# Shared row semaphores for the first MoE's gathers and the second MoE's scatters, with four scatters in flight

A Trainium2 kernel in raw Bass, reviewed for correctness before it was run.

## The reference

~~~python
import numpy as np
import jax
import jax.numpy as jnp
def _softmax(x, axis=-1):
    return jax.nn.softmax(x, axis=axis)
def _gelu(x):
    return jax.nn.gelu(x, approximate=True)
def _silu(x):
    return jax.nn.silu(x)
def _sigmoid(x):
    return jax.nn.sigmoid(x)
def _layernorm(x, axis=-1, eps=1e-05):
    m = jnp.mean(x, axis=axis, keepdims=True)
    v = jnp.var(x, axis=axis, keepdims=True)
    return (x - m) / jnp.sqrt(v + eps)
def _scatter_add(tgt, idx, src, axis=0):
    return tgt.at[idx].add(src)
def _segment_sum(src, seg, n):
    return jax.ops.segment_sum(src, seg, n)
kernel_name = 'mk_hybrid_d1_jaxref_r8_1c411d'
def setup_inputs(seed: int=0):
    np.random.seed(seed)
    _w = jnp.asarray
    def _L0_attn_a_setup():
        import jax, jax.numpy as jnp
        import numpy as np
        EPS = 1e-12
        def _l2norm(t):
            n = jnp.linalg.norm(t, axis=-1, keepdims=True)
            return t / jnp.maximum(n, EPS)
        key = jax.random.key(seed)
        kx, kq, kk, kv = jax.random.split(key, 4)
        B, N, D = (8, 512, 128)
        s = 1.0 / np.sqrt(D)
        return {'x': jax.random.normal(kx, (B, N, D), dtype=jnp.float32), 'W_q': jax.random.normal(kq, (D, D), dtype=jnp.float32) * s, 'W_k': jax.random.normal(kk, (D, D), dtype=jnp.float32) * s, 'W_v': jax.random.normal(kv, (D, D), dtype=jnp.float32) * s}
    _L0_attn_a_in = _L0_attn_a_setup()
    def _L0_attn_b_setup():
        import jax, jax.numpy as jnp
        import numpy as np
        DIM = 128
        N_HEADS = 16
        HEAD_DIM = DIM // N_HEADS
        SCALE = HEAD_DIM ** (-0.5)
        key = jax.random.key(seed)
        ks = jax.random.split(key, 5)
        x = jax.random.normal(ks[0], (4, 256, DIM), dtype=jnp.float32)
        bound = 1.0 / np.sqrt(DIM)
        qkv_w = jax.random.uniform(ks[1], (3 * DIM, DIM), minval=-bound, maxval=bound, dtype=jnp.float32)
        qkv_b = jax.random.uniform(ks[2], (3 * DIM,), minval=-bound, maxval=bound, dtype=jnp.float32)
        out_w = jax.random.uniform(ks[3], (DIM, DIM), minval=-bound, maxval=bound, dtype=jnp.float32)
        out_b = jax.random.uniform(ks[4], (DIM,), minval=-bound, maxval=bound, dtype=jnp.float32)
        return {'x': x, 'qkv_w': qkv_w, 'qkv_b': qkv_b, 'out_w': out_w, 'out_b': out_b}
    _L0_attn_b_in = _L0_attn_b_setup()
    def _L0_ffn_setup():
        import jax, jax.numpy as jnp
        import numpy as np
        TOP_K = 2
        def _mlp(x, w1, b1, w2, b2):
            h = jax.nn.gelu(jnp.einsum('bsd,di->bsi', x, w1) + b1)
            return jnp.einsum('bsi,id->bsd', h, w2) + b2
        key = jax.random.key(seed)
        ks = jax.random.split(key, 8)
        B, S, D, I, E = (2, 256, 128, 512, 8)
        s_in = 1.0 / np.sqrt(D)
        s_mid = 1.0 / np.sqrt(I)
        return {'x': jax.random.normal(ks[0], (B, S, D), jnp.float32), 'gate_w': jax.random.normal(ks[1], (D, E), jnp.float32) * s_in, 'gate_b': jnp.zeros((E,), jnp.float32), 'sh_w1': jax.random.normal(ks[2], (D, I), jnp.float32) * s_in, 'sh_b1': jnp.zeros((I,), jnp.float32), 'sh_w2': jax.random.normal(ks[3], (I, D), jnp.float32) * s_mid, 'sh_b2': jnp.zeros((D,), jnp.float32), 'ew1': jax.random.normal(ks[4], (E, D, I), jnp.float32) * s_in, 'eb1': jnp.zeros((E, I), jnp.float32), 'ew2': jax.random.normal(ks[5], (E, I, D), jnp.float32) * s_mid, 'eb2': jnp.zeros((E, D), jnp.float32)}
    _L0_ffn_in = _L0_ffn_setup()
    _d = {'L0_attn_a_x': _L0_attn_a_in['x'], 'L0_attn_a_W_q': _L0_attn_a_in['W_q'], 'L0_attn_a_W_k': _L0_attn_a_in['W_k'], 'L0_attn_a_W_v': _L0_attn_a_in['W_v'], 'L0_attn_b_qkv_w': _L0_attn_b_in['qkv_w'], 'L0_attn_b_qkv_b': _L0_attn_b_in['qkv_b'], 'L0_attn_b_out_w': _L0_attn_b_in['out_w'], 'L0_attn_b_out_b': _L0_attn_b_in['out_b'], 'L0_ffn_gate_w': _L0_ffn_in['gate_w'], 'L0_ffn_gate_b': _L0_ffn_in['gate_b'], 'L0_ffn_sh_w1': _L0_ffn_in['sh_w1'], 'L0_ffn_sh_b1': _L0_ffn_in['sh_b1'], 'L0_ffn_sh_w2': _L0_ffn_in['sh_w2'], 'L0_ffn_sh_b2': _L0_ffn_in['sh_b2'], 'L0_ffn_ew1': _L0_ffn_in['ew1'], 'L0_ffn_eb1': _L0_ffn_in['eb1'], 'L0_ffn_ew2': _L0_ffn_in['ew2'], 'L0_ffn_eb2': _L0_ffn_in['eb2']}
    _x0 = _d['L0_attn_a_x']
    _d['L0_attn_a_x'] = jax.random.normal(jax.random.fold_in(jax.random.key(seed), 1), (16, 256, 128), dtype=_x0.dtype)
    del _x0
    return _d
def reference(L0_attn_a_x, L0_attn_a_W_q, L0_attn_a_W_k, L0_attn_a_W_v, L0_attn_b_qkv_w, L0_attn_b_qkv_b, L0_attn_b_out_w, L0_attn_b_out_b, L0_ffn_gate_w, L0_ffn_gate_b, L0_ffn_sh_w1, L0_ffn_sh_b1, L0_ffn_sh_w2, L0_ffn_sh_b2, L0_ffn_ew1, L0_ffn_eb1, L0_ffn_ew2, L0_ffn_eb2):
    def _L0_attn_a_ref(x, W_q, W_k, W_v):
        import jax, jax.numpy as jnp
        import numpy as np
        EPS = 1e-12
        def _l2norm(t):
            n = jnp.linalg.norm(t, axis=-1, keepdims=True)
            return t / jnp.maximum(n, EPS)
        Q = _l2norm(jnp.einsum('bnd,ed->bne', x, W_q))
        K = _l2norm(jnp.einsum('bnd,ed->bne', x, W_k))
        V = jnp.einsum('bnd,ed->bne', x, W_v)
        C = x.shape[1]
        global_feat = jnp.sum(K * V, axis=1, keepdims=True) / C
        return Q * global_feat
    def _L0_attn_b_ref(x, qkv_w, qkv_b, out_w, out_b):
        import jax, jax.numpy as jnp
        import numpy as np
        DIM = 128
        N_HEADS = 16
        HEAD_DIM = DIM // N_HEADS
        SCALE = HEAD_DIM ** (-0.5)
        b, n, dim = x.shape
        qkv = x @ qkv_w.T + qkv_b
        qkv = qkv.reshape(b, n, 3, N_HEADS, HEAD_DIM)
        qkv = jnp.transpose(qkv, (2, 0, 3, 1, 4))
        q, k, v = (qkv[0], qkv[1], qkv[2])
        attn = jnp.einsum('bhqd,bhkd->bhqk', q, k) * SCALE
        attn = jax.nn.softmax(attn, axis=-1)
        out = jnp.einsum('bhqk,bhkd->bhqd', attn, v)
        out = jnp.transpose(out, (0, 2, 1, 3)).reshape(b, n, dim)
        return out @ out_w.T + out_b
    def _L0_ffn_ref(x, gate_w, gate_b, sh_w1, sh_b1, sh_w2, sh_b2, ew1, eb1, ew2, eb2):
        import jax, jax.numpy as jnp
        import numpy as np
        TOP_K = 2
        def _mlp(x, w1, b1, w2, b2):
            h = jax.nn.gelu(jnp.einsum('bsd,di->bsi', x, w1) + b1)
            return jnp.einsum('bsi,id->bsd', h, w2) + b2
        E = ew1.shape[0]
        router_probs = jax.nn.softmax(jnp.einsum('bsd,de->bse', x, gate_w) + gate_b, axis=-1)
        expert_values, expert_indices = jax.lax.top_k(router_probs, k=TOP_K)
        expert_values = expert_values / (jnp.sum(expert_values, axis=-1, keepdims=True) + 1e-09)
        h = jax.nn.gelu(jnp.einsum('bsd,edi->bsei', x, ew1) + eb1)
        all_outputs = jnp.einsum('bsei,eid->bsed', h, ew2) + eb2
        one_hot = jax.nn.one_hot(expert_indices, E, dtype=x.dtype)
        weights_E = (one_hot * expert_values[..., None]).sum(axis=2)
        moe_out = jnp.einsum('bse,bsed->bsd', weights_E, all_outputs)
        return x + _mlp(x, sh_w1, sh_b1, sh_w2, sh_b2) + moe_out
    x = L0_attn_a_x
    x = x + _L0_attn_a_ref(_layernorm(x, axis=-1), L0_attn_a_W_q, L0_attn_a_W_k, L0_attn_a_W_v)
    x = x + _L0_ffn_ref(_layernorm(x, axis=-1), L0_ffn_gate_w, L0_ffn_gate_b, L0_ffn_sh_w1, L0_ffn_sh_b1, L0_ffn_sh_w2, L0_ffn_sh_b2, L0_ffn_ew1, L0_ffn_eb1, L0_ffn_ew2, L0_ffn_eb2)
    x = x + _L0_attn_b_ref(_layernorm(x, axis=-1), L0_attn_b_qkv_w, L0_attn_b_qkv_b, L0_attn_b_out_w, L0_attn_b_out_b)
    x = x + _L0_ffn_ref(_layernorm(x, axis=-1), L0_ffn_gate_w, L0_ffn_gate_b, L0_ffn_sh_w1, L0_ffn_sh_b1, L0_ffn_sh_w2, L0_ffn_sh_b2, L0_ffn_ew1, L0_ffn_eb1, L0_ffn_ew2, L0_ffn_eb2)
    return x
_drawn_inputs = setup_inputs
def setup_inputs(seed=0):
    import zlib
    import numpy as np
    out = dict(_drawn_inputs(seed))
    spreads = {'L0_ffn_gate_b': (0.0, 0.1),
     'L0_ffn_sh_b1': (0.0, 0.1),
     'L0_ffn_sh_b2': (0.0, 0.1),
     'L0_ffn_eb1': (0.0, 0.1),
     'L0_ffn_eb2': (0.0, 0.1)}
    factors = {'L0_attn_a_W_q': 26.22,
     'L0_attn_a_W_k': 27.651,
     'L0_attn_a_W_v': 27.262,
     'L0_attn_b_qkv_b': 3.123}
    for name, (base, spread) in spreads.items():
        noise = np.random.default_rng([zlib.crc32(name.encode()), seed]).standard_normal(out[name].shape)
        drawn = base * np.exp(spread * noise) if base else spread * noise
        out[name] = jnp.asarray(drawn.astype(out[name].dtype))
    for name, factor in factors.items():
        out[name] = (out[name] * factor).astype(out[name].dtype)
    return out
~~~

## The kernel before

This version passed the check below.

Parts that the change does not touch are left out, as marked.

~~~python
from contextlib import ExitStack
import concourse.bass as bass
from concourse import mybir
F32 = mybir.dt.float32
F16 = mybir.dt.float16
I32 = mybir.dt.int32
ALU = mybir.AluOpType
ACT = mybir.ActivationFunctionType
AX_X = mybir.AxisListType.X
ds = bass.ds
def build(nc, x, W_q, W_k, W_v, qkv_w, qkv_b, out_w, out_b, gate_w, gate_b, sh_w1, sh_b1, sh_w2,
          sh_b2, ew1, eb1, ew2, eb2, out):
    NBATCH, SEQ, D = x.shape
    P = 128
    T = NBATCH * SEQ // P
    CB = SEQ // P
    E, _, I = ew1.shape
    NE = E + 1
    CH = I // P
    TOPK = 2
    BT = 2
    BR = BT * P
    NBLK = (TOPK * T * P + E * (BR - 1)) // BR
    LOOPED = (NBLK - 3) // 4
    REST = NBLK - 4 * LOOPED
    NT = NBLK * BT
    NS = T // BT
    AHEAD = (10, 10)
    RW = 2 * D + 2 * E
    ER = T * P + BR
    NO_ROW = 1 << 20
    FAR = 1e30
    GC = 4
    NC = T // GC
    NG = 4
    GT, GB = T // NG, NBATCH // NG
    PARTS = ((0, 2 * GT), (2 * GT, GT), (3 * GT, GT))
    STORES = ((0, 4), (4, 4), (8, 4), (12, 2), (14, 2))
    NEXT = ((0, 2), (2, 2), (4, 4), (8, 8), (16, 8), (24, 8))
    NHEAD, HD = 16, D // 16
    HG = NHEAD // 4
    assert (D, CB, HD) == (128, 2, 8) and REST == 3 and NS % 4 == 0 and GB == 4
    XS = 8.0
    WS = 64.0
    PS = XS * WS
    KX = 16384.0
    RND = 12582912.0
    def mid(n):
        return (n - 1) / (2.0 * n)
    MIDDLE = T * P // 2
    assert MIDDLE <= 2048
    B2 = 0
    BG = B2 + D
    BV = BG + E
    BO = BV + D
    BN = BO + D
    ctx = ExitStack()
    with ctx:
        def sb(name, shape, dt):
            return ctx.enter_context(nc.sbuf_tensor(name, shape, dt))
        def sem(name):
            return ctx.enter_context(nc.semaphore(name))
        xres = sb("xres", [P, T, D], F32)
        xn = sb("xn", [P, T, D], F32)
        hl = sb("hl", [P, T, RW], F16)
        xT = sb("xT", [P, T, 2 * P], F16)
        w1s = sb("w1s", [P, NE, 2, I], F16)
# ... lines 68 to 121 left out
        xg = sb("xg", [P, 4, 2 * BR], F16)
        yst = sb("yst", [P, 4, BT, D], F32)
        gy = sb("gy", [P, 4, 4, D], F32)
        didx = sb("didx", [P, 4, BT], I32)
        prob = sb("prob", [P, T, E], F32)
        slot_f = sb("slot_f", [P, TOPK, 2 * GT], F32)
# ... lines 128 to 153 left out
        ps = ctx.enter_context(nc.psum_tensor("ps", [P, 8, 512], F32))
        rows_dram = nc.dram_tensor("rows0", [T * P, 2 * D], F16, kind="Internal").ap()
        y_dram = nc.dram_tensor("ysorted0", [NT * P, D], F32, kind="Internal").ap()
        region_dram = nc.dram_tensor("rows1", [E * ER + BR, RW], F16, kind="Internal").ap()
        ytok_dram = nc.dram_tensor("ytok1", [TOPK * T * P, D], F32, kind="Internal").ap()
        erow = gy[:, :, :, :].rearrange("p v u d -> p (v u d)").bitcast(F16)[:, 0:4 * BT * RW].rearrange(
            "p (v t n) -> p v t n", v=4, t=BT)
        shifted = onerow[:, :, :, :, :].rearrange("p u c k n -> p (u c k n)").bitcast(F32)[:, 0:T * E].rearrange(
            "p (t e) -> p t e", t=T)
        bdone = onerow[:, :, :, :, :].rearrange("p u c k n -> p (u c k n)").bitcast(F32)[
            :, T * E:T * E + NBLK * E].rearrange("p (n e) -> p n e", n=NBLK)
        hl_dest = hl[:, :, :].rearrange("p t n -> p (t n)").bitcast(I32).rearrange(
            "p (t n) -> p t n", t=T)[:, :, D:D + E]
        erow_dest = gy[:, :, :, :].rearrange("p v u d -> p (v u d)").bitcast(I32)[:, 0:2 * BT * RW].rearrange(
            "p (v t n) -> p v t n", v=4, t=BT)[:, :, :, D:D + E]
        pad_dest = pad[:, :].bitcast(I32)[:, D:D + E]
        glog = cum[:, :, :].rearrange("p e t -> p (e t)")[:, 0:3 * GT * E].rearrange("p (t e) -> p t e", e=E)
# ... lines 171 to 208 left out
        for at, n, b in ((B2, D, sh_b2), (BV, D, qkv_b[2 * D:3 * D]), (BO, D, out_b), (BG, E, gate_b)):
            rows = min(P, n)
            BIASES.append((at, n, rows, col, b.rearrange("(p c) -> p c", p=rows)))
            col += n // rows
        NBIAS = col
        x_in = [sem(f"x_in{g}") for g in range(NG)]
# ... lines 215 to 256 left out
        class Post:
            merge = sem("p_merge")
            var = sem("p_var")
            std = sem("p_std")
            rstd = sem("p_rstd")
            norm = sem("p_norm")
            hi = sem("p_hi")
            lo = sem("p_lo")
            added = sem("p_added")
            turned = sem("p_turned")
            xT = sem("p_xT")
            logits = sem("p_logits")
            gate = sem("p_gate")
            shifted = sem("p_shifted")
            exp = sem("p_exp")
            mask = sem("p_mask")
            rank = sem("p_rank")
            ranked = sem("p_ranked")
            slot = sem("p_slot")
            step = sem("p_step")
            summed = sem("p_summed")
            table = sem("p_table")
            padded = sem("p_padded")
            sent = sem("p_sent")
            load = [sem(f"p_load{v}") for v in range(4)]
            didx = sem("p_didx")
            y_in = [sem(f"p_y_in{v}") for v in range(4)]
        class Mix:
            qkv = sem("a_qkv")
            qv = sem("a_qv")
            ssq = sem("a_ssq")
            std = sem("a_std")
            clamped = sem("a_clamped")
            rnorm = sem("a_rnorm")
            kv = sem("a_kv")
            mean = sem("a_mean")
            qg = sem("a_qg")
            done = sem("a_done")
        class Moe:
            def __init__(self, r):
                self.ahead = AHEAD[r]
                if r == 0:
                    self.logits = sem("m0_logits")
                    self.shifted = sem("m0_shifted")
                    self.exp = sem("m0_exp")
                    self.step = sem("m0_step")
                    self.mask = sem("m0_mask")
                    self.rank = sem("m0_rank")
                    self.onehot = sem("m0_onehot")
                    self.inblk = sem("m0_inblk")
                    self.numbered = sem("m0_numbered")
                    self.index = sem("m0_index")
                    self.tok = sem("m0_tok")
                    self.rows_out = sem("m0_rows_out")
                    self.gath = [sem(f"m0_gath{u}") for u in range(4)]
                    self.ygath = [sem(f"m0_ygath{u}") for u in range(4)]
                self.up = sem(f"m{r}_up")
                self.gelu = sem(f"m{r}_gelu")
                self.hi = sem(f"m{r}_hi")
                self.split = sem(f"m{r}_split")
                self.down = sem(f"m{r}_down")
                self.y = sem(f"m{r}_y")
                self.turn = sem(f"m{r}_turn")
                self.xg = sem(f"m{r}_xg")
                self.y_out = [sem(f"m{r}_y_out{u}") for u in range(4)]
                self.half = sem(f"m{r}_half")
                self.last = sem(f"m{r}_last")
        VBATCH = (NBATCH - 7, NBATCH - 5, NBATCH - 3, NBATCH - 1)
        SBATCH = [b for b in range(NBATCH) if b not in VBATCH]
        def copied(r, b):
            if b in VBATCH:
                return Ln.xTv, len(VBATCH) * r + VBATCH.index(b) + 1
            return Ln.xT, len(SBATCH) * r + SBATCH.index(b) + 1
        moe = [Moe(r) for r in range(2)]
        class Att:
            zeroed = sem("t_zeroed")
            full = sem("t_full")
            hi = sem("t_hi")
            qk = sem("t_qk")
            band = sem("t_band")
            stack = sem("t_stack")
            v = sem("t_v")
            score = sem("t_score")
            mx = sem("t_mx")
            neghi = sem("t_neghi")
            neg = sem("t_neg")
            q2 = sem("t_q2")
            scoreT = sem("t_scoreT")
            prob = sem("t_prob")
            pv = sem("t_pv")
            oT = sem("t_oT")
            rsum = sem("t_rsum")
            attn = sem("t_attn")
            ahi = sem("t_ahi")
            alo = sem("t_alo")
            done = sem("t_done")
        AT = {"back0": 1, "turn": 2, "maxima1": 2, "QK": 4, "values": 5, "back1": 6, "Q0": 7, "Q1": 9, "attn": 9,
              "maxima0": 10, "K0": 12, "out": 12, "K1": 14}
        ORDER = tuple(AT)
        POSTS = {7: {6: ("P", 0), 11: ("P", 1)}, 8: {6: ("P", 2), 11: ("P", 3)},
                 11: {0: ("P", 4), 6: ("P", 5), 8: ("P", 6), 11: ("P", 7), 13: ("gate", 7)}, 12: {8: ("rank", 0)},
                 14: {6: ("P", 8), 8: ("P", 9), 11: ("P", 10), 12: ("P", 11), 15: ("gate", 11)}, 15: {9: ("rank", 1)}}
        VARS = {5: 0, 9: 1, 13: 2}
        STACKS = {"Q0": (0, 0), "Q1": (0, 1), "K0": (1, 0), "K1": (1, 1)}
        BANDS = {7: ("Q0", 0), 8: ("Q0", 1), 9: ("Q1", 2), 10: ("Q1", 3), 12: ("K0", 1), 13: ("K0", 0), 14: ("K1", 3),
                 15: ("K1", 2)}
        FILLS = 3
# ... lines 364 to 379 left out
        class Body:
            def __init__(self, b, at, names, before, group=None, split=None):
                posts = {x: s for s, x in POSTS.get(b, {}).items()}
                def ended(name):
# ... lines 384 to 399 left out
        LAST = NBATCH - 1
        def attention(start, body, end):
# ... lines 402 to 410 left out
            second = ["values"] + stacks[:-1] + ["maxima0", "K1"]
            start(Body(-2, 0, stacks, FILLS * [None]),
                  Body(-1, len(stacks), second, last_fills(-2, stacks)))
            at, before = len(stacks) + len(second), second
            for b in range(NBATCH):
                output, ahead, project = b > 0, b < LAST, b < LAST - 1
                kinds = names(b, output, ahead, project, project)
                group = b // GB + 3 if b % GB == 1 and b < LAST - 2 else None
                split = sum(t <= CB * (b + 2) for t, _ in NEXT)
                body(b, b % 2, Body(b, at, kinds, last_fills(b - 1, before), group, split), output, ahead, project)
                at, before = at + len(kinds), kinds
            end(Body(LAST + 1, at, ["back0", "back1", "attn", "out"], last_fills(LAST, before)), LAST)
        block = ctx.enter_context(nc.Block())
        HB = [ps[:, 2 + 2 * u:4 + 2 * u, :].rearrange("p b n -> p (b n)") for u in range(2)]
        YB = [ps[:, 6 + u, 0:BT * D].rearrange("p (k d) -> p k d", k=BT) for u in range(2)]
        TB = [ps[:, u, :].bitcast(F16) for u in range(2)]
        LB = [ps[:, 4 + u, :].bitcast(F16) for u in range(4)]
        IDX = ps[:, 0, T * E:T * E + NT]
        GATE = ps[:, 0, 0:T * E]
        RANK = ps[:, 1, 0:E * T]
        TOT = ps[:, 1, E * T:2 * E * T]
# ... lines 432 to 442 left out
        def pads():
            return pad[:, :].unsqueeze(1).to_broadcast([P, BT, RW])
        def turn_of(m, n):
            return n if n < m.ahead else NBLK + n
# ... lines 447 to 449 left out
        def _(sp):
# ... lines 451 to 458 left out
            sp.dma_start(b1nat[E * CH:NE * CH, :], sh_b1.rearrange("(c p) -> c p", p=P)).then_inc(wnat_in, 16)
            for at, n, rows, c, b in BIASES:
                sp.dma_start(bnat[0:rows, c:c + n // rows], b).then_inc(bias_in, 16)
            for j in range(2):
                sp.dma_start(qkb[:, j:j + 1], qkv_b[j * D:(j + 1) * D].rearrange("(p c) -> p c", p=P))\
# ... lines 464 to 478 left out
            sp.wait_ge(bias_lo, 1)
            for at, n, rows, c, b in BIASES:
                for r, half in ((0, bhi), (1, blo)):
                    sp.dma_start(bt[r:r + 1, at:at + n], half[0:rows, c:c + n // rows]).then_inc(bias_rows, 16)
            sp.wait_ge(ewt_used, E - 1)
            expert(E, 0, sh_w1, sh_w2.rearrange("(c p) d -> p c d", p=P))
            sp.wait_ge(const_made, 2)
            sp.dma_start(block_rows(E * ER), pads()).then_inc(Post.padded, 16)
            def store_rows():
                m, l = moe[0], Ln
                rows = rows_dram.rearrange("(t p) n -> p t n", p=P)
                for g in range(NG):
                    sp.wait_ge(l.lo, NG + g + 1)
                    sp.dma_start(group(rows, g), group(hl, g)[:, :, 0:2 * D]).then_inc(m.rows_out, 16)
                ys = y_dram.rearrange("(n k p) d -> p n k d", p=P, k=BT)
                def store(n, u):
                    sp.wait_ge(m.y, 2 + m.ahead + n + 1)
                    sp.dma_start(ys[:, ds(n, 1), :, :], yst[:, u:u + 1, :, :]).then_inc(m.y_out[u], 16)
                with sp.Fori(0, LOOPED) as i:
                    for u in range(4):
                        store(4 * i + u, u)
                for u in range(REST):
                    store(4 * LOOPED + u, u)
            def registers(tile, n, k, most):
                return nc.values_load_multi_w_load_instructions(
                    tile[0:1, ds(n, k)], engines=[mybir.EngineType.SP], min_val=0, max_val=most,
                    skip_runtime_bounds_check_because="VectorE kept it within 0 and that")[1]
            def load_blocks():
                sp.wait_ge(Post.table, 1)
                ends = registers(pad_i, 0, E, E * ER - BR)
                for x in range(E):
                    sp.dma_start(block_rows(ends[x]), pads()).then_inc(Post.padded, 16)
                sp.wait_ge(Post.padded, 16 * (E + 1))
                sp.wait_ge(Post.sent, 16 * TOPK * T)
                def fetch(n, v, row):
                    if not (isinstance(n, int) and n < 4):
                        sp.wait_ge(moe[1].turn, n - 3)
                        sp.wait_ge(Post.didx, n - 3)
                    sp.dma_start(erow[:, v, :, :], block_rows(row)).then_inc(Post.load[v], 16)
                rows = registers(brow_i, 0, 4, E * ER)
                for v in range(4):
                    fetch(v, v, rows[v])
                with sp.Fori(1, LOOPED) as i:
                    rows = registers(brow_i, 4 * i, 4, E * ER)
                    for v in range(4):
                        fetch(4 * i + v, v, rows[v])
                rows = registers(brow_i, 4 * LOOPED, REST, E * ER)
                for v in range(REST):
                    fetch(4 * LOOPED + v, v, rows[v])
            def load_results():
                m = moe[1]
                for u in range(4):
                    sp.wait_ge(m.y_out[u], 16 * BT * len(range(u, NBLK, 4)))
                ys = ytok_dram.rearrange("(k p t) d -> k p t d", k=TOPK, p=P)
                for f in range(NC):
# ... lines 534 to 541 left out
            for first, n in STORES:
                sp.wait_ge(moe[1].last, CB * (first + n))
                sp.dma_start(od[:, ds(first, n), :], xrows[:, ds(first, n), :]).then_inc(stored, 16)
            sp.wait_ge(stored, 16 * len(STORES))
        @block.gpsimd
        def _(pool):
# ... lines 548 to 610 left out
            pool.memset(place16[:, :, :, :], 0.0)
            link(pool.memset(vx[:, :, :, :, :], 0.0))
            pool.memset(vx[:, :, :, :, HD:HD + 1], 1.0)
            for j, halves in ((0, (0, 0, 1)), (1, (0, 1, 0))):
                for rep, h in enumerate(halves):
                    last = pool.tensor_copy(
                        place16[:, j, h, :].rearrange("p (h s) -> p h s", s=32)[:, :, rep * HD:(rep + 1) * HD],
                        ident16[:, :].rearrange("p (h d) -> p h d", d=HD))
            last.then_inc(slots_made, 1)
            def moe_rows():
                m = moe[0]
                for u in range(4):
                    pool.sem_inc(m.y_out[u], 16)
                pool.wait_ge(m.tok, 1)
                def fetch_rows(f):
                    if f >= 4:
                        pool.wait_ge(m.turn, f - 3)
                    for t in range(BT):
                        n = BT * f + t
                        pool.indirect_dma_start(grow[:, BT * (f % 4) + t, :], None, rows_dram,
                                                bass.IndirectOffsetOnAxis(ap=tok_i[:, n:n + 1], axis=0))\
                            .then_inc(m.gath[f % 4], 16)
                pool.wait_ge(m.rows_out, 16 * NG)
                for f in range(NBLK):
                    fetch_rows(f)
                for u in range(4):
                    pool.wait_ge(m.y_out[u], 16 * (len(range(u, NBLK, 4)) + 1))
            def fetch_y(f):
                for c in range(CB):
                    for k in range(TOPK):
                        t = CB * f + c
                        pool.indirect_dma_start(gy[:, f % 4, TOPK * c + k, :], None, y_dram,
                                                bass.IndirectOffsetOnAxis(ap=slot_i[:, k, t:t + 1], axis=0))\
                            .then_inc(moe[0].ygath[f % 4], 16)
            def combine(f):
                link(pool.tensor_tensor(two(xres, f), two(xres, f), two(xn, f), ALU.add))
                pool.wait_ge(moe[0].ygath[f % 4], 64 * (f // 4 + 1))
                y = gy[:, f % 4, :, :].rearrange("p (c k) d -> p c k d", k=TOPK)
                w = wtop[:, :, CB * f:CB * (f + 1)].rearrange("p k c -> p c k").unsqueeze(3)
                link(pool.tensor_tensor(y, y, w.to_broadcast([P, CB, TOPK, D]), ALU.mult))
                link(pool.tensor_tensor(y[:, :, 0, :], y[:, :, 0, :], y[:, :, 1, :], ALU.add))
                pool.tensor_tensor(two(xres, f), two(xres, f), y[:, :, 0, :], ALU.add).then_inc(Next.combined, 1)
            def root(t, n):
# ... lines 654 to 659 left out
            def next_rows(g):
# ... lines 661 to 669 left out
                pool.wait_ge(Next.hi, g + 1)
                h = next_group(hl, g)
                pool.tensor_tensor(h[:, :, D:2 * D], xnb, h[:, :, 0:D], ALU.subtract).then_inc(Next.lo, 1)
            def post_rows(g):
# ... lines 674 to 679 left out
            def post_lo(g):
                pool.wait_ge(Post.hi, g + 1)
                h = group(hl, g)
                pool.tensor_tensor(h[:, :, D:2 * D], group(xn, g), h[:, :, 0:D], ALU.subtract).then_inc(Post.lo, 1)
            def over(ap, axis, n):
# ... lines 685 to 695 left out
                link(pool.tensor_tensor(half[:, :, 0:4], half[:, :, 0:4], half[:, :, 4:8], ALU.add))
                link(pool.tensor_tensor(half[:, :, 0:2], half[:, :, 0:2], half[:, :, 2:4], ALU.add))
                pool.tensor_tensor(msum[:, 0, :], half[:, :, 0], half[:, :, 1], ALU.add).then_inc(Post.summed, 1)
            def place_first():
                n = PARTS[0][1]
                pool.wait_ge(Post.ranked, 1)
                link(pool.tensor_tensor(gcnt, gcnt, over(ebase[:, :], 2, n), ALU.add))
                for k in range(TOPK):
                    last = pool.tensor_tensor(chosen[:, k, :, :], part_of(mask[k], 0),
                                              gcnt.rearrange("p e t -> p t e"), ALU.mult)
                link(last)
                for k in range(TOPK):
                    fold(slot_f[:, k, :], chosen[:, k, :, :], ALU.add)
                pool.tensor_copy(slot_i[:, :, 0:n], slot_f[:, :, :]).then_inc(Post.slot, 1)
            def post_send(first, end):
                g = first // GT
                assert (end - 1) // GT == g
                pool.wait_ge(Post.lo, g + 1)
                pool.wait_ge(Post.slot, max(g, 1))
                for t in range(first, end):
                    for k in range(TOPK):
                        pool.indirect_dma_start(
                            region_dram, bass.IndirectOffsetOnAxis(ap=slot_i[:, k, t:t + 1], axis=0),
                            hl[:, t, :], None).then_inc(Post.sent, 16)
            def send_results():
                m = moe[1]
                most = pool.to_reg(TOPK * T * P - 1)
                for n in range(NBLK):
                    u = n % 4
                    pool.wait_ge(m.y, 2 + m.ahead + n + 1)
                    for t in range(BT):
                        pool.indirect_dma_start(
                            ytok_dram, bass.IndirectOffsetOnAxis(ap=didx[:, u, t:t + 1], axis=0),
                            yst[:, u, t, :], None, bounds_check=most, oob_is_err=False)\
                            .then_inc(m.y_out[u], 16)
            moe_rows()
            fetch_y(0)
            fetch_y(1)
            next_root(0)
            pool.memset(negmax, 0.0).then_inc(Att.zeroed, 1)
            pool.wait_ge(moe[0].ygath[1], 64)
            fetch_y(2)
            next_root(1)
            fetch_y(3)
            pool.wait_ge(moe[0].last, 2)
            fetch_y(4)
            next_root(2)
            pool.wait_ge(moe[0].y, 2 + NBLK + NS)
            for g in range(3, len(NEXT)):
                first = NEXT[g][0] // CB
                for f in range(first, first + GB):
# ... lines 747 to 749 left out
                    if f + 1 < first + GB:
                        if f < 7:
                            pool.wait_ge(moe[0].last, 2 * (f - 2))
                        else:
                            pool.wait_ge(Next.combined, f - 6)
# ... lines 755 to 773 left out
        def _(pe):
# ... lines 775 to 781 left out
            def norm_turns(r, gate):
                l, first = Ln, r * NBATCH
                def turn(b, u, g):
                    pe.wait_ge(l.lo, NG * r + g + 1)
                    for c in range(CB):
                        for h in range(2):
                            o = c * 2 * P + h * P
                            last = pe.transpose(LB[u][:, o:o + P],
                                                hl[:, 2 * b + c, h * D:(h + 1) * D], ident16[:, :])
                    last.then_inc(l.turned, 1)
                def logits(b):
# ... lines 793 to 811 left out
                if gate:
                    last.then_inc(moe[r - 1].logits, 1)
            def mix():
                pe.wait_ge(wT_lo, 1)
# ... lines 816 to 843 left out
            def post_turn(o, b):
                pe.wait_ge(Post.lo, b // GB + 1)
                for c in range(CB):
                    for h in range(2):
                        at = c * 2 * P + h * P
                        last = pe.transpose(o[:, at:at + P], hl[:, 2 * b + c, h * D:(h + 1) * D], ident16[:, :])
                return last
            def post_logits(o, b):
# ... lines 852 to 873 left out
            def moe_blocks(r):
                m = moe[r]
                def rank():
                    pe.wait_ge(m.mask, 1)
# ... lines 878 to 891 left out
                def down_routed(n, u, e):
                    pe.wait_ge(m.split, n + 1)
                    pe.wait_ge(m.y, m.ahead + n + 1)
                    for c in range(CH):
                        f = slice(c * D, (c + 1) * D)
                        whi, wlo = w2s[:, ds(e, 1), 0, f], w2s[:, ds(e, 1), 1, f]
                        for k, (h, w) in enumerate(((hhi, whi), (hlo, whi), (hhi, wlo))):
                            for t in range(BT):
                                at = c * BR + t * P
                                last = pe.matmul(YB[u % 2][:, t, :], h[:, u % 2, at:at + P], w,
                                                 start=(c, k, t) == (0, 0, 0), stop=(c, k, t) == (CH - 1, 2, BT - 1),
                                                 skip_group_check=True)
                    last.then_inc(m.down, 1)
                def up_shared(n):
                    up(turn_of(m, n), turn_of(m, n), E, two(xT, n)[:, :, 0:P], two(xT, n)[:, :, P:2 * P])
                def down_shared(n):
                    q = turn_of(m, n)
                    pe.wait_ge(m.gelu, q + 1)
                    pe.wait_ge(m.y, q + 1)
                    for c in range(CH):
                        for t in range(BT):
                            at = c * BR + t * P
                            pe.matmul(YB[q % 2][:, t, :], h32[:, q % 2, at:at + P], w2f[:, c * D:(c + 1) * D],
                                      start=(c, t) == (0, 0), stop=False, skip_group_check=True)
                    for t in range(BT):
                        last = pe.matmul(YB[q % 2][:, t, :], ones16[:, :], bt[:, B2:B2 + D],
                                         start=False, stop=t == BT - 1, skip_group_check=True)
                    last.then_inc(m.down, 1)
                def number(g, u):
                    pe.wait_ge(m.onehot, g + 1)
                    pe.wait_ge(m.numbered, g + 1)
                    for c in range(4):
                        for k in range(TOPK):
                            last = mm(IDX, onerow[:, u, c, k, :], oneblk[:, u, c, k, :], False, False)
                    last.then_inc(m.index, 1)
                pe.wait_ge(ewt_used, NE)
                def turn(n, u, i):
                    if r == 0:
                        pe.wait_ge(m.gath[u], 16 * BT * (i + 1))
                    else:
                        pe.wait_ge(Post.load[u], 16 * (i + 1))
                    for h in range(2):
                        for t in range(BT):
                            o = h * BR + t * P
                            f = slice(h * D, (h + 1) * D)
                            last = pe.transpose(TB[u % 2][:, o:o + P],
                                                grow[:, BT * u + t, f] if r == 0 else erow[:, u, t, f], ident16[:, :])
                    last.then_inc(m.turn, 1)
                def inverse_beside_shared():
                    up_shared(0)
                    up_shared(1)
                    down_shared(0)
                    rank()
                    mm(IDX, zero16[:, :], zero16[:, 0:NT], True, False)
                    for n in range(1, m.ahead):
                        if n + 1 < m.ahead:
                            up_shared(n + 1)
                        if 4 <= n < 8:
                            number(2 * n - 7, 1)
                        if n == 7:
# ... lines 952 to 1020 left out
            def next_turn(b):
                pe.wait_ge(Next.lo, b + 1)
                for c in range(CB):
                    for h in range(2):
                        o = c * 2 * P + h * P
                        last = pe.transpose(TB[b][:, o:o + P], hl[:, 2 * b + c, h * D:(h + 1) * D], ident16[:, :])
                last.then_inc(Next.turned, 1)
            def attn_fill(body, name):
                before = body.free(name)
                if before is not None:
                    pe.wait_ge(*before)
                return ps[:, 5 + body.bank(name), :]
            def turn_ahead(body, b):
                o = attn_fill(body, "turn").bitcast(F16)
                pe.wait_ge(Next.lo, body.split)
                for c in range(CB):
                    for h in range(2):
                        at = c * 2 * P + h * P
                        last = pe.transpose(o[:, at:at + P],
                                            hl[:, ds(CB * b + c, 1), h * D:(h + 1) * D].rearrange("p c d -> p (c d)"),
                                            ident16[:, :])
                last.then_inc(Att.full, 1)
# ... lines 1043 to 1064 left out
            def band(body, s, b):
# ... lines 1066 to 1071 left out
                else:
                    o = ps[:, 5 + body.bank(name), :]
                    pe.wait_ge(Att.band, 4 * (b - 2) + place(name) + 1)
                n, rows = x - 2 * half, slice(32 * x, 32 * x + 32)
                on = o[:, n * SEQ:(n + 1) * SEQ]
                pe.matmul(on, place16[rows, j, 0, x * P:(x + 1) * P], qkhi[rows, j, :], start=True, stop=False)
                pe.matmul(on, place16[rows, j, 1, x * P:(x + 1) * P], qklo[rows, j, :], start=False, stop=True)\
                    .then_inc(Att.band if opens(s) else Att.full, 1)
            def values(body, b):
# ... lines 1081 to 1235 left out
            mix()
            pe.wait_ge(bias_rows, 2 * 16 * len(BIASES))
            norm_turns(1, True)
            moe_blocks(0)
            next_turn(0)
            pe.wait_ge(slots_made, 1)
            pe.wait_ge(moe[0].y, 2 + NBLK + NS)
            attention(attn_start, attn_body, attn_end)
            moe_blocks(1)
        @block.scalar
        def _(act):
# ... lines 1247 to 1250 left out
            def norm(r):
# ... lines 1252 to 1258 left out
                def hi(g):
                    if g in ((1, 3), (2,))[r]:
                        act.wait_ge(l.by_act, (g // 2 + 2, 5)[r])
                    else:
                        act.wait_ge(l.norm, ((1, None, 2, None), (3, 4, None, 5))[r][g])
                    act.activation(group(hl, g)[:, :, 0:D], group(xn, g), ACT.Copy, scale=XS).then_inc(l.hi, 1)
                def copy_out(b):
                    act.wait_ge(l.turned, first + b + 1)
# ... lines 1267 to 1315 left out
            def post_hi(g):
                act.wait_ge(Post.norm, g + 1)
                act.activation(group(hl, g)[:, :, 0:D], group(xn, g), ACT.Copy).then_inc(Post.hi, 1)
            def post_copy(o, b):
                act.activation(two(xT, b), o[:, 0:4 * P].rearrange("p (c f) -> p c f", c=CB), ACT.Copy)\
# ... lines 1321 to 1330 left out
            def moe_blocks(r):
                m = moe[r]
                if r == 0:
                    act.wait_ge(m.shifted, 1)
# ... lines 1335 to 1407 left out
            def next_hi(g):
                act.wait_ge(Next.norm, g + 1)
                act.activation(next_group(hl, g)[:, :, 0:D], xnb[:, 0:NEXT[g][1], :], ACT.Copy).then_inc(Next.hi, 1)
            def next_copy(b):
                act.wait_ge(Next.turned, b + 1)
# ... lines 1413 to 1458 left out
            def attn_body(b, u, body, output, ahead, project2):
                for s in range(16):
# ... lines 1461 to 1477 left out
                    if s == 9 and output:
                        attn_hi(body)
                    if s == 10 and body.group is not None:
                        next_hi(body.group)
                    if s == 11:
# ... lines 1483 to 1535 left out
        def _(dve):
# ... lines 1537 to 1557 left out
            def norm(r):
# ... lines 1559 to 1563 left out
                dve.wait_ge(l.merge, 2 * r + 1)
                dve.tensor_scalar(mean[:, :], mean[:, :], 0.5, None, ALU.mult)
                dve.tensor_tensor(gap[:, :], gap[:, :], gap[:, :], ALU.mult).then_inc(l.merge, 1)
                dve.wait_ge(l.merge, 2 * r + 2)
# ... lines 1568 to 1658 left out
            class Route:
# ... lines 1660 to 1746 left out
                def table():
# ... lines 1748 to 1762 left out
                    link(dve.scalar_tensor_tensor(brow[:, :], brow[:, :], float(BR), bexpf[:, :], ALU.mult, ALU.add))
                    dve.tensor_scalar(brow_i[:, :], brow[:, :], float(E * ER), None, ALU.min).then_inc(Post.table, 1)
                def weights(first, last):
                    link, ts = Route.link, slice(PARTS[first][0], sum(PARTS[last]))
# ... lines 1767 to 1816 left out
            def moe_blocks(r):
# ... lines 1818 to 1870 left out
                def split(n, u):
                    dve.wait_ge(m.gelu, m.ahead + n + 1)
                    dve.tensor_scalar(hhi[:, u, :], h32[:, u, :], XS, None, ALU.mult).then_inc(m.hi, 1)
                    dve.wait_ge(m.hi, n + 1)
                    dve.scalar_tensor_tensor(hlo[:, u, :], h32[:, u, :], XS, hhi[:, u, :], ALU.mult, ALU.subtract)\
# ... lines 1876 to 1887 left out
                def invert():
# ... lines 1889 to 1898 left out
                    dve.wait_ge(m.index, T // 4 + 1)
                    dve.tensor_scalar(tok_i[:, :], IDX, float(MIDDLE), None, ALU.add).then_inc(m.tok, 1)
                    for n in range(7, m.ahead):
                        result_shared(n)
# ... lines 1903 to 1929 left out
                def destination(n, u, i, e):
                    dve.wait_ge(Post.load[u], 16 * (i + 1))
                    if not (isinstance(i, int) and i == 0):
                        dve.wait_ge(m.y_out[u], 16 * BT * i)
                    dve.tensor_copy(didx[:, u, :], erow_dest[:, u, :, ds(e, 1)].rearrange("p t a -> p (t a)"))\
                        .then_inc(Post.didx, 1)
# ... lines 1936 to 2018 left out
            def add_norm(h):
                ts = slice(2 * CB * h, 2 * CB * (h + 1))
                dve.wait_ge(moe[0].y, 2 + moe[0].ahead)
                dve.tensor_tensor(xres[:, ts, :], xres[:, ts, :], xn[:, ts, :], ALU.add).then_inc(Ln.added, 1)
            def next_stats(g):
                t, n = NEXT[g]
                dve.wait_ge(moe[0].last, t + n)
                for j in range(n):
                    last = dve.bn_stats(stats[:, ds(t + j, 1), :], xres[:, ds(t + j, 1), :])
# ... lines 2028 to 2104 left out
            def negate(b, jp):
                slots = negmax.rearrange("p c (h s) -> p c h s", s=32)[:, :, 8 * jp:8 * jp + 8, :]
                largest = mx[:, :, 8 * jp:8 * jp + 8]
                dve.wait_ge(Att.mx, 16 * b + 8 * jp + 8)
                dve.tensor_scalar(slots[:, :, :, 24], largest, -1.0 / KX, None, ALU.mult).then_inc(Att.neghi, 1)
                dve.wait_ge(Att.neghi, 2 * b + jp + 1)
                dve.scalar_tensor_tensor(slots[:, :, :, 25], largest, -1.0 / KX, slots[:, :, :, 24],
# ... lines 2112 to 2224 left out
            norm(0)
            dve.wait_ge(bias_in, 16 * len(BIASES))
            dve.wait_ge(const_made, 2)
            dve.tensor_scalar(bhi[:, 0:NBIAS - 1], bnat[:, 0:NBIAS - 1], WS, None, ALU.mult)
# ... lines 2229 to 2247 left out
_INS = ['L0_attn_a_x', 'L0_attn_a_W_q', 'L0_attn_a_W_k', 'L0_attn_a_W_v', 'L0_attn_b_qkv_w', 'L0_attn_b_qkv_b',
        'L0_attn_b_out_w', 'L0_attn_b_out_b', 'L0_ffn_gate_w', 'L0_ffn_gate_b', 'L0_ffn_sh_w1', 'L0_ffn_sh_b1',
        'L0_ffn_sh_w2', 'L0_ffn_sh_b2', 'L0_ffn_ew1', 'L0_ffn_eb1', 'L0_ffn_ew2', 'L0_ffn_eb2']
def kernel(**inputs):
# ... lines 2252 to 2256 left out
    for name in _INS:
        a = np.ascontiguousarray(inputs[name])
        arrays[f"in_{name}"] = a
        args.append(nc.dram_tensor(f"in_{name}", a.shape, mybir.dt.from_np(a.dtype), kind="ExternalInput").ap())
    shape = inputs['L0_attn_a_x'].shape
    args.append(nc.dram_tensor("out_x", shape, F32, kind="ExternalOutput").ap())
# ... lines 2263 to 2266 left out
~~~

## The change

The change drops the single counter for the row scatters of the second MoE. It reuses the four semaphores that count the first MoE's row gathers, renamed `rows`, so the kernel needs one semaphore fewer. Scatter `n` raises `rows[n % 4]` and is issued only after scatter `n - 4` has landed, so each semaphore has at most one scatter in flight. A helper, `landed(n)`, gives the semaphore and the absolute value that stand for that scatter, counted on top of the gathers.

~~~diff
--- before.py
+++ after.py
@@ -276,9 +276,8 @@
             step = sem("p_step")
             summed = sem("p_summed")
             table = sem("p_table")
             padded = sem("p_padded")
-            sent = sem("p_sent")
             load = [sem(f"p_load{v}") for v in range(4)]
             didx = sem("p_didx")
             y_in = [sem(f"p_y_in{v}") for v in range(4)]
         class Mix:
@@ -307,9 +306,9 @@
                     self.numbered = sem("m0_numbered")
                     self.index = sem("m0_index")
                     self.tok = sem("m0_tok")
                     self.rows_out = sem("m0_rows_out")
-                    self.gath = [sem(f"m0_gath{u}") for u in range(4)]
+                    self.rows = [sem(f"m0_rows{u}") for u in range(4)]
                     self.ygath = [sem(f"m0_ygath{u}") for u in range(4)]
                 self.up = sem(f"m{r}_up")
                 self.gelu = sem(f"m{r}_gelu")
                 self.hi = sem(f"m{r}_hi")
@@ -327,8 +326,10 @@
             if b in VBATCH:
                 return Ln.xTv, len(VBATCH) * r + VBATCH.index(b) + 1
             return Ln.xT, len(SBATCH) * r + SBATCH.index(b) + 1
         moe = [Moe(r) for r in range(2)]
+        def landed(n):
+            return moe[0].rows[n % 4], 16 * (BT * len(range(n % 4, NBLK, 4)) + n // 4 + 1)
         class Att:
             zeroed = sem("t_zeroed")
             full = sem("t_full")
             hi = sem("t_hi")
@@ -508,9 +509,10 @@
                 ends = registers(pad_i, 0, E, E * ER - BR)
                 for x in range(E):
                     sp.dma_start(block_rows(ends[x]), pads()).then_inc(Post.padded, 16)
                 sp.wait_ge(Post.padded, 16 * (E + 1))
-                sp.wait_ge(Post.sent, 16 * TOPK * T)
+                for n in range(TOPK * T - 4, TOPK * T):
+                    sp.wait_ge(*landed(n))
                 def fetch(n, v, row):
                     if not (isinstance(n, int) and n < 4):
                         sp.wait_ge(moe[1].turn, n - 3)
                         sp.wait_ge(Post.didx, n - 3)
@@ -628,9 +630,9 @@
                     for t in range(BT):
                         n = BT * f + t
                         pool.indirect_dma_start(grow[:, BT * (f % 4) + t, :], None, rows_dram,
                                                 bass.IndirectOffsetOnAxis(ap=tok_i[:, n:n + 1], axis=0))\
-                            .then_inc(m.gath[f % 4], 16)
+                            .then_inc(m.rows[f % 4], 16)
                 pool.wait_ge(m.rows_out, 16 * NG)
                 for f in range(NBLK):
                     fetch_rows(f)
                 for u in range(4):
@@ -713,11 +715,14 @@
                 pool.wait_ge(Post.lo, g + 1)
                 pool.wait_ge(Post.slot, max(g, 1))
                 for t in range(first, end):
                     for k in range(TOPK):
+                        n = TOPK * t + k
+                        if n >= 4:
+                            pool.wait_ge(*landed(n - 4))
                         pool.indirect_dma_start(
                             region_dram, bass.IndirectOffsetOnAxis(ap=slot_i[:, k, t:t + 1], axis=0),
-                            hl[:, t, :], None).then_inc(Post.sent, 16)
+                            hl[:, t, :], None).then_inc(moe[0].rows[n % 4], 16)
             def send_results():
                 m = moe[1]
                 most = pool.to_reg(TOPK * T * P - 1)
                 for n in range(NBLK):
@@ -926,9 +931,9 @@
                     last.then_inc(m.index, 1)
                 pe.wait_ge(ewt_used, NE)
                 def turn(n, u, i):
                     if r == 0:
-                        pe.wait_ge(m.gath[u], 16 * BT * (i + 1))
+                        pe.wait_ge(m.rows[u], 16 * BT * (i + 1))
                     else:
                         pe.wait_ge(Post.load[u], 16 * (i + 1))
                     for h in range(2):
                         for t in range(BT):
~~~

## The check

The check is the build for the chip, then a run in the instruction-level simulator with its race detector on. The run must end, and the outputs must be finite and agree with the reference within bounds. The ways it can end:

A. it passes
B. a data race: two accesses to the same memory (SBUF, PSUM or DRAM) that nothing orders, a PSUM bank conflict among them
C. a semaphore race: a wait that different increments can meet, or an increment or clear that is not ordered with a wait and can change what the wait sees
D. deadlock or hang: instructions wait on each other for ever, whether the build finds the cycle, the simulator stops, or the run times out
E. NaN or inf turns up in an output or on the way
F. wrong values: finite, but they differ from the reference by more than the check allows
G. a read of memory that was never written or still holds another tile's data, or an access out of bounds
H. the build refuses the kernel: no space, an operand or instruction that the hardware rules do not allow, or a check of the builder such as low-precision accumulation
I. the chip stops the program with an error

## The review, before the run

**Constants.** `T` = 32 and `TOPK * T` = 64. `NBLK` = 10232 // 256 = 39, so `len(range(u, 39, 4))` is 10, 10, 10, 9.

**Gather counts.** `fetch_rows(f)` issues `BT` = 2 DMAs on `m.rows[f % 4]`, 16 each. The totals are 320, 320, 320 and 288. PE waits for `16 * BT * (i + 1)`. Its last waits are block 36 (u=0, 320), 37 (u=1, 320), 38 (u=2, 320) and 35 (u=3, 288). Each equals the full gather total, so only the rename differs from the passing version. Slot reuse still goes through `pool.wait_ge(m.turn, f - 3)`, which follows PE's wait on that slot's earlier pair.

**Scatter counts.** `landed(n)` is 16 * (gathers on that semaphore + n // 4 + 1). Scatter 0 brings `rows[0]` to 336 and scatter 4 to 352. Scatter 3 brings `rows[3]` to 304. Scatters 60 to 63 give 576, 576, 576 and 544, which are exact totals, so the offset for the shorter fourth list is right.

**Could a scatter satisfy a gather's wait?** Scatters 0 to 3 have no wait on `rows`, so this needs another chain. `moe_rows` ends with `pool.wait_ge(m.y_out[u], 16 * (len(range(u, NBLK, 4)) + 1))`; the extra 1 is Pool's own initial `sem_inc`. All 39 stores have therefore landed. Each store follows `m.y`, the down and up matmuls, and PE's turn after its wait on `rows`. Every PE wait is past before Pool issues any scatter.

**Could two increments satisfy one scatter wait?** Scatter `n` is issued after `pool.wait_ge(*landed(n - 4))`, the previous increment on the same semaphore. One scatter per semaphore is in flight, so the partial increments of two DMAs cannot mix. The Trainium skill's DMA page ("DMA: Bandwidth & Descriptors") warns of that mixing for shared semaphores, and here it is excluded. The two gathers of a block do share one, but PE waits for their full sum.

**SP side.** `load_blocks` waits for `landed(60)` to `landed(63)`. These are final values on all four semaphores, so all 64 scatters into `region_dram` have landed before `fetch` reads it. `erow` aliases `gy`. The old wait also ordered Pool's last `combine` ahead of SP's loads, and the new one does too, because Pool issues the scatters itself, after it has waited for later compute of its own.

**Deadlock.** Pool waits only on DMAs it issued earlier, provided `post_send` is called with rising `t`. The calls are in elided lines. The waits on `Post.lo` and `Post.slot` rise with the group, and the assertion keeps each call in one group. If a call ran out of order, `landed(n - 4)` would name an unissued scatter and Pool would hang. This place deserves the least trust. The scatters need nothing from a blocked engine, so later Pool work is only delayed.

**Source buffers.** `hl[:, t, :]` is read after `Post.lo`, and `slot_i` after `Post.slot`. The change adds ordering and removes none.

**Names.** `rows` exists only on `moe[0]`. The PE use is under `r == 0`, and the others write `moe[0].rows` or use `m = moe[0]`. The local `rows` in `load_blocks` does not touch the attribute, and `n` in `post_send` is local. `landed` is defined after `moe`. A leftover `Post.sent` or `gath` in elided code would stop the build, but every visible use was updated.

**Numerics, shapes, space.** Addresses, operands and arithmetic are unchanged, and one semaphore is freed.

Chances: A 90%, B 2%, C 3%, D 2%, E 0.3%, F 0.7%, G 0.5%, H 1%, I 0.5%.

Forecast: A

## The result

The version passed the check. It also gave the right result on a Trainium2 chip.

## An earlier try

An earlier version of this change failed with a semaphore race:

~~~text
SemaphoreRace: Pool (I-1258) waits for semaphore $167 p_sent >= 16, which can be met by Pool (I-1231) (incremented it to 16) and also by Pool (I-1240) (incremented it to 64): on hardware the wait may pass after either.
~~~

From that version to this one:

~~~diff
--- before.py
+++ after.py
@@ -25,19 +25,18 @@
     REST = NBLK - 4 * LOOPED
     NT = NBLK * BT
     NS = T // BT
     AHEAD = (10, 10)
     RW = 2 * D + 2 * E
     ER = T * P + BR
     NO_ROW = 1 << 20
     FAR = 1e30
     GC = 4
-    SENDS = 4
     NC = T // GC
     NG = 4
     GT, GB = T // NG, NBATCH // NG
     PARTS = ((0, 2 * GT), (2 * GT, GT), (3 * GT, GT))
     STORES = ((0, 4), (4, 4), (8, 4), (12, 2), (14, 2))
     NEXT = ((0, 2), (2, 2), (4, 4), (8, 8), (16, 8), (24, 8))
     NHEAD, HD = 16, D // 16
     HG = NHEAD // 4
     assert (D, CB, HD) == (128, 2, 8) and REST == 3 and NS % 4 == 0 and GB == 4
@@ -272,19 +271,18 @@
             exp = sem("p_exp")
             mask = sem("p_mask")
             rank = sem("p_rank")
             ranked = sem("p_ranked")
             slot = sem("p_slot")
             step = sem("p_step")
             summed = sem("p_summed")
             table = sem("p_table")
             padded = sem("p_padded")
-            sent = sem("p_sent")
             load = [sem(f"p_load{v}") for v in range(4)]
             didx = sem("p_didx")
             y_in = [sem(f"p_y_in{v}") for v in range(4)]
         class Mix:
             qkv = sem("a_qkv")
             qv = sem("a_qv")
             ssq = sem("a_ssq")
             std = sem("a_std")
             clamped = sem("a_clamped")
@@ -303,19 +301,19 @@
                     self.step = sem("m0_step")
                     self.mask = sem("m0_mask")
                     self.rank = sem("m0_rank")
                     self.onehot = sem("m0_onehot")
                     self.inblk = sem("m0_inblk")
                     self.numbered = sem("m0_numbered")
                     self.index = sem("m0_index")
                     self.tok = sem("m0_tok")
                     self.rows_out = sem("m0_rows_out")
-                    self.gath = [sem(f"m0_gath{u}") for u in range(4)]
+                    self.rows = [sem(f"m0_rows{u}") for u in range(4)]
                     self.ygath = [sem(f"m0_ygath{u}") for u in range(4)]
                 self.up = sem(f"m{r}_up")
                 self.gelu = sem(f"m{r}_gelu")
                 self.hi = sem(f"m{r}_hi")
                 self.split = sem(f"m{r}_split")
                 self.down = sem(f"m{r}_down")
                 self.y = sem(f"m{r}_y")
                 self.turn = sem(f"m{r}_turn")
                 self.xg = sem(f"m{r}_xg")
@@ -323,18 +321,20 @@
                 self.half = sem(f"m{r}_half")
                 self.last = sem(f"m{r}_last")
         VBATCH = (NBATCH - 7, NBATCH - 5, NBATCH - 3, NBATCH - 1)
         SBATCH = [b for b in range(NBATCH) if b not in VBATCH]
         def copied(r, b):
             if b in VBATCH:
                 return Ln.xTv, len(VBATCH) * r + VBATCH.index(b) + 1
             return Ln.xT, len(SBATCH) * r + SBATCH.index(b) + 1
         moe = [Moe(r) for r in range(2)]
+        def landed(n):
+            return moe[0].rows[n % 4], 16 * (BT * len(range(n % 4, NBLK, 4)) + n // 4 + 1)
         class Att:
             zeroed = sem("t_zeroed")
             full = sem("t_full")
             hi = sem("t_hi")
             qk = sem("t_qk")
             band = sem("t_band")
             stack = sem("t_stack")
             v = sem("t_v")
             score = sem("t_score")
@@ -504,19 +504,20 @@
                 return nc.values_load_multi_w_load_instructions(
                     tile[0:1, ds(n, k)], engines=[mybir.EngineType.SP], min_val=0, max_val=most,
                     skip_runtime_bounds_check_because="VectorE kept it within 0 and that")[1]
             def load_blocks():
                 sp.wait_ge(Post.table, 1)
                 ends = registers(pad_i, 0, E, E * ER - BR)
                 for x in range(E):
                     sp.dma_start(block_rows(ends[x]), pads()).then_inc(Post.padded, 16)
                 sp.wait_ge(Post.padded, 16 * (E + 1))
-                sp.wait_ge(Post.sent, 16 * TOPK * T)
+                for n in range(TOPK * T - 4, TOPK * T):
+                    sp.wait_ge(*landed(n))
                 def fetch(n, v, row):
                     if not (isinstance(n, int) and n < 4):
                         sp.wait_ge(moe[1].turn, n - 3)
                         sp.wait_ge(Post.didx, n - 3)
                     sp.dma_start(erow[:, v, :, :], block_rows(row)).then_inc(Post.load[v], 16)
                 rows = registers(brow_i, 0, 4, E * ER)
                 for v in range(4):
                     fetch(v, v, rows[v])
                 with sp.Fori(1, LOOPED) as i:
@@ -624,19 +625,19 @@
                     pool.sem_inc(m.y_out[u], 16)
                 pool.wait_ge(m.tok, 1)
                 def fetch_rows(f):
                     if f >= 4:
                         pool.wait_ge(m.turn, f - 3)
                     for t in range(BT):
                         n = BT * f + t
                         pool.indirect_dma_start(grow[:, BT * (f % 4) + t, :], None, rows_dram,
                                                 bass.IndirectOffsetOnAxis(ap=tok_i[:, n:n + 1], axis=0))\
-                            .then_inc(m.gath[f % 4], 16)
+                            .then_inc(m.rows[f % 4], 16)
                 pool.wait_ge(m.rows_out, 16 * NG)
                 for f in range(NBLK):
                     fetch_rows(f)
                 for u in range(4):
                     pool.wait_ge(m.y_out[u], 16 * (len(range(u, NBLK, 4)) + 1))
             def fetch_y(f):
                 for c in range(CB):
                     for k in range(TOPK):
                         t = CB * f + c
@@ -709,24 +710,24 @@
                     fold(slot_f[:, k, :], chosen[:, k, :, :], ALU.add)
                 pool.tensor_copy(slot_i[:, :, 0:n], slot_f[:, :, :]).then_inc(Post.slot, 1)
             def post_send(first, end):
                 g = first // GT
                 assert (end - 1) // GT == g
                 pool.wait_ge(Post.lo, g + 1)
                 pool.wait_ge(Post.slot, max(g, 1))
                 for t in range(first, end):
                     for k in range(TOPK):
-                        under_way = TOPK * t + k
-                        if under_way >= SENDS:
-                            pool.wait_ge(Post.sent, 16 * (under_way - SENDS + 1))
+                        n = TOPK * t + k
+                        if n >= 4:
+                            pool.wait_ge(*landed(n - 4))
                         pool.indirect_dma_start(
                             region_dram, bass.IndirectOffsetOnAxis(ap=slot_i[:, k, t:t + 1], axis=0),
-                            hl[:, t, :], None).then_inc(Post.sent, 16)
+                            hl[:, t, :], None).then_inc(moe[0].rows[n % 4], 16)
             def send_results():
                 m = moe[1]
                 most = pool.to_reg(TOPK * T * P - 1)
                 for n in range(NBLK):
                     u = n % 4
                     pool.wait_ge(m.y, 2 + m.ahead + n + 1)
                     for t in range(BT):
                         pool.indirect_dma_start(
                             ytok_dram, bass.IndirectOffsetOnAxis(ap=didx[:, u, t:t + 1], axis=0),
@@ -925,19 +926,19 @@
                     pe.wait_ge(m.onehot, g + 1)
                     pe.wait_ge(m.numbered, g + 1)
                     for c in range(4):
                         for k in range(TOPK):
                             last = mm(IDX, onerow[:, u, c, k, :], oneblk[:, u, c, k, :], False, False)
                     last.then_inc(m.index, 1)
                 pe.wait_ge(ewt_used, NE)
                 def turn(n, u, i):
                     if r == 0:
-                        pe.wait_ge(m.gath[u], 16 * BT * (i + 1))
+                        pe.wait_ge(m.rows[u], 16 * BT * (i + 1))
                     else:
                         pe.wait_ge(Post.load[u], 16 * (i + 1))
                     for h in range(2):
                         for t in range(BT):
                             o = h * BR + t * P
                             f = slice(h * D, (h + 1) * D)
                             last = pe.transpose(TB[u % 2][:, o:o + P],
                                                 grow[:, BT * u + t, f] if r == 0 else erow[:, u, t, f], ident16[:, :])
                     last.then_inc(m.turn, 1)
~~~

## Why

**Which scatter a wait stands for.** The earlier try decides this. It kept up to four scatters in flight on one counter, `Post.sent`, and waited for `16 * (under_way - SENDS + 1)`.

For scatter 4 that wait is 16, while scatters 0 to 3 may all be in flight and can bring the counter to 64. The tool reported this shape: `p_sent >= 16`, met by an instruction that "incremented it to 16" and "also" by one that "incremented it to 64". Reaching 16 therefore did not say that scatter 0 had landed.

In this version scatter `n` raises `moe[0].rows[n % 4]`. From scatter 4 on, before it is issued, Pool runs `pool.wait_ge(*landed(n - 4))`, which waits for the previous scatter on that same semaphore. At most one scatter per semaphore is in flight, so only one increment can reach the value. The sends were split this way and the check then passed.

**The offset for the gathers.** The semaphores already hold the first MoE's gathers when scatter 0 is issued. With `NBLK` = 39 and `BT` = 2, the totals are 320, 320, 320 and 288. `landed` counts them with `BT * len(range(n % 4, NBLK, 4))`.

Scatter 3 brings `rows[3]` to 304, and `landed(3)` is 16 * (18 + 1) = 304. Two slips here were not run:
- Ten blocks for every semaphore would make `landed(3)` 336. Pool would wait for that before scatter 7, the next increment of `rows[3]`, and would hang.
- With no offset, `landed(60)` would be 256, which the gathers alone exceed. SP could then read `region_dram` before the scatters had landed.

**Gather waits against scatter increments.** PE waits with `pe.wait_ge(m.rows[u], 16 * BT * (i + 1))`, and scatters 0 to 3 have no wait on `rows`. A scatter issued while PE still waited could stand in for a gather.

The end of `moe_rows` rules this out: `pool.wait_ge(m.y_out[u], 16 * (len(range(u, NBLK, 4)) + 1))`. The extra 1 is Pool's own `sem_inc`, so the wait covers all 39 result stores. Each store follows that block's `m.y`, and the block's result follows its turn on PE. All of PE's waits on `rows` are therefore past.

The two gathers of a block share a semaphore, but PE waits for their full sum. The next pair on that semaphore waits for `m.turn`.

**SP's read.** The loop over `range(TOPK * T - 4, TOPK * T)` waits for scatters 60 to 63, at 576, 576, 576 and 544. Each is the final value of its semaphore and implies all sixteen scatters on it.

**Progress.** The waits on `landed` in `post_send` name scatters that Pool has already issued, as long as `post_send` is called with rising `t` and no gaps. Those calls are in lines left out, and the completed run supports their order.

**Not settled.** No run with the sharing but without the `y_out` waits is shown, so that chain is read from code. Several of its links between turn and result are in lines left out. No timing is shown, so nothing says whether four in flight is faster or slower than the unlimited sends before.

## On a chip

This version also gave the right result on a Trainium2 chip, but how often or under what timings it ran is not shown. The Trainium skill's "DMA: Bandwidth & Descriptors" says that up to 16 DMA engines finish independently, each adding 1 to the semaphore, so two DMAs in flight on one semaphore can mix their counts. For the scatters the code itself excludes that mixing, through `pool.wait_ge(*landed(n - 4))`; one run on the chip need not meet a bad timing.

## The review in hindsight

The review was right. The deciding step was "One scatter per semaphore is in flight, so the partial increments of two DMAs cannot mix", which names the property that the earlier try lacked; the tool had reported its absence.

The second useful step was working out the totals 320, 320, 320 and 288. They show that the fourth list is shorter and that `landed` allows for it.

The third was asking whether a scatter could satisfy a gather's wait, and closing the question with the `y_out` waits at the end of `moe_rows`.

It put the least trust in the order of the `post_send` calls, which are in lines left out; the run ended, so no such hang occurred.

## What to carry to other kernels

When several DMAs may be in flight and a wait must mean one particular DMA, give each slot in flight its own semaphore, and check that the last DMA on it has been waited for before the next one is issued; a wait for an intermediate value of a shared counter can be met by a different DMA. A wait for the final total of a shared counter stands for all its DMAs together, and the version before the change passed the check with one; check that nothing else can raise the counter before that wait is past. When a semaphore is used again for a later phase, work out the exact count the first phase leaves on each one, uneven lists included, and find the line that puts every old wait before the first new increment.
